# A change to a kernel

A Trainium2 kernel in raw Bass. Each change is traced through the code before it is run; then its result is given, and at the end why.

## The inputs

From the reference program:

~~~python
kernel_name = 'mk_sandwich_d1_jaxref_r8_8b87e7'
~~~

The reference program's inputs, by name, type and shape:

~~~text
L0_attn_hidden_states: float32 [2, 512, 512]
L0_attn_Wq_a: float32 [512, 192]
L0_attn_q_a_ln_w: float32 [192]
L0_attn_Wq_b: float32 [192, 6144]
L0_attn_Wkv_a: float32 [512, 128]
L0_attn_kv_a_ln_w: float32 [64]
L0_attn_Wkv_b: float32 [64, 8192]
L0_attn_Wo: float32 [4096, 512]
L0_ffn_w1q: float32 [1376, 128]
L0_ffn_a1: float32 [2, 512]
L0_ffn_b1: float32 [1376, 2]
L0_ffn_w3q: float32 [1376, 128]
L0_ffn_a3: float32 [2, 512]
L0_ffn_b3: float32 [1376, 2]
L0_ffn_w2q: float32 [512, 344]
L0_ffn_a2: float32 [2, 1376]
L0_ffn_b2: float32 [512, 2]
~~~

## The kernel

This version passes the check below. Parts that the changes do not touch are left out, as marked.

~~~python
import concourse.bass as bass
from concourse import mybir
import numpy as np
F32 = mybir.dt.float32
F32R = mybir.dt.float32r
ALU = mybir.AluOpType
ACT = mybir.ActivationFunctionType
AX = mybir.AxisListType
P = 128
BATCH, SEQ, D = 2, 512, 512
TOK = BATCH * SEQ
TB = TOK // P
QB = SEQ // P
DC = D // P
H, PAIRS = 32, 16
RQ, RKV = 192, 64
NOPE, ROPE, VD = 128, 64, 128
HR = ROPE // 2
LAT = RQ + RKV + ROPE
SCALE = float(NOPE + ROPE) ** -0.5
LN_EPS, RMS_EPS = 1e-5, 1e-6
BIG = 3.0e38
XB = 5
UNITS = 2 * QB
PU = BATCH * UNITS
HID, RANK = 1376, 2
FOLD = 4
W2C = HID // FOLD
RT = (W2C + P - 1) // P
RROWS = [min(P, W2C - P * r) for r in range(RT)]
SQ_COLS = 2 * 2 * P + 2 * RKV + 2 * 2 * ROPE
SV_COLS = 2 * RKV + 2 * D
LORA_SCALE = 0.5
CST_BYTES = 4 * (3 * SEQ + 8)
class Semaphores(dict):
    __getattr__ = dict.__getitem__
class Map:
    def __init__(self, nc, start, end):
        self.nc, self.at, self.end = nc, start, end
    def take(self, name, shape, dt=F32):
        t = self.nc.alloc_sbuf_tensor_at(name, shape, dt, offset=self.at)
        self.at += (4 * int(np.prod(shape[1:])) + 31) // 32 * 32
        assert self.at <= self.end, (name, self.at, self.end)
        return t
def build(nc, x_d, wa_d, lnw_d, cst_d, kcs_d, sq_d, sv_d, w13_d, bs_d, a13_d, a2_d, w2_d, b2_d, out_d):
    wvo_d = nc.dram_tensor("wvo_scratch", [PAIRS, P, D], F32, kind="Internal").ap()
    top = nc.sbuf_usable_end // 32 * 32
# ... lines 48 to 52 left out
    ot = keep.take("ot", [P, TB, PAIRS, P])
    late = keep.at
    mask = cst[:, 0:SEQ]
    cos1 = cst[:, SEQ:2 * SEQ]
    sin1 = cst[:, 2 * SEQ:3 * SEQ]
    eps = keep_eps
    eps_ln, eps_rms = eps[:, 0:1], eps[:, 1:2]
    att = Map(nc, late, top)
    ql_hi = att.take("ql_hi", [P, 2, TOK], F32R)
    ql_lo = att.take("ql_lo", [P, 2, TOK], F32R)
    sq = att.take("sq", [P, SQ_COLS])
    w1_hi = att.take("w1_hi", [P, 2, P], F32R)
    w1_lo = att.take("w1_lo", [P, 2, P], F32R)
    w2 = att.take("w2", [P, 2, P], F32R)
    kt_hi = att.take("kt_hi", [P, TOK], F32R)
    kt_lo = att.take("kt_lo", [P, TOK], F32R)
    kvn = att.take("kvn", [P, TB, P])
    sv = att.take("sv", [P, SV_COLS])
    qt_hi = att.take("qt_hi", [P, BATCH, 2, SEQ], F32R)
    qt_lo = att.take("qt_lo", [P, BATCH, 2, SEQ], F32R)
    small = att.take("small", [P, 64])
    early_end = att.at
    qrot = att.take("qrot", [P, 2, SEQ])
    qswp = att.take("qswp", [P, 2, SEQ])
    ss = att.take("ss", [P, 2, SEQ])
    pr = att.take("pr", [P, 4, SEQ])
    rb = att.take("rb", [P, QB, 2, RKV])
    rsb = att.take("rsb", [P, SEQ])
    vs = att.take("vs", [P, D])
    pt = att.take("pt", [P, 2, 2, QB, SEQ])
    negmax = small[:, 0:8]
    rsum = small[:, 8:24]
    rinv = small[:, 24:32]
    fir = Map(nc, start + 4 * P + 32 + CST_BYTES, late)
    xa = fir.take("xa", [P, TB, D])
    xn = fir.take("xn", [P, TB, D])
    xt_hi = fir.take("xt_hi", [P, 4, DC, P], F32R)
    xt_lo = fir.take("xt_lo", [P, 4, DC, P], F32R)
    qn = fir.take("qn", [P, TB, 2 * P])
    fi2 = Map(nc, early_end, top)
    wa = fi2.take("wa", [P, DC, LAT])
    wa_hi = fi2.take("wa_hi", [P, DC, LAT], F32R)
    wa_lo = fi2.take("wa_lo", [P, DC, LAT], F32R)
    lnw = fi2.take("lnw", [P, RQ + RKV])
    kcs = fi2.take("kcs", [P, QB, 2, ROPE])
    kra = fi2.take("kra", [P, TB, ROPE])
    krb = fi2.take("krb", [P, TB, ROPE])
    sqj = fi2.take("sqj", [P, 2, RQ])
    st1 = fi2.take("st1", [P, TB, 16])
    pro = Map(nc, late, top - 4 * 2 * PAIRS * D)
    wv_raw = pro.take("wv_raw", [P, 3, 2, D])
    o_s = pro.take("o_s", [P, 2, 2, PAIRS // 2, P], F32R)
    x1 = pro.take("x1", [P, TB, D])
    xn2 = pro.take("xn2", [P, D])
    fold = pro.take("fold", [P, P])
    xn2t = pro.take("xn2t", [P, DC, P])
    xft = pro.take("xft", [P, TOK])
    a13 = pro.take("a13", [P, DC, 96])
    lg = pro.take("lg", [P, TOK], F32R)
    lu = pro.take("lu", [P, TOK], F32R)
# ... lines 113 to 138 left out
    bank = [nc.alloc_psum_tensor(f"bank{i}", [P, 512], F32) for i in range(8)]
    def sems(phase, words):
        return Semaphores((n, nc.alloc_semaphore(f"{phase}_{n}")) for n in words.split())
    f = sems("first", """eps_set table_set stats_made_raw ident_zero ident_made wa_in lnw_in cst_in kcs_in stats_made std_made rstd_made xn_made
        x_turned xt_hi_made xt_split wa_hi_made wa_split lat_made squares_summed std_rms_made rstd_rms_made
        qn_made krot_parts kvn_made qk_turned qk_hi_made qk_split""")
    x_in = [nc.alloc_semaphore(f"x_in{t}") for t in range(TB)]
# ... lines 146 to 156 left out
    with block:
        @block.sync
        def _(sp):
            sp.dma_start(xa[:, 0, :], xb[0]).then_inc(x_in[0], 16)
            sp.dma_start(wa[:, :, :], wa_d).then_inc(f.wa_in, 16)
            for t in range(1, 4):
                sp.dma_start(xa[:, t, :], xb[t]).then_inc(x_in[t], 16)
            sp.dma_start(lnw[:, :], lnw_d).then_inc(f.lnw_in, 16)
            sp.dma_start(kcs[:, :, :, :], kcs_d).then_inc(f.kcs_in, 16)
            sp.dma_start(sq[:, :], sq_d[0]).then_inc(a.sq_in, 16)
            for t in range(4, TB):
                sp.dma_start(xa[:, t, :], xb[t]).then_inc(x_in[t], 16)
            sp.dma_start(cst[:, :], cst_d).then_inc(f.cst_in, 16)
            sp.dma_start(sv[:, :], sv_d[0]).then_inc(a.sv_in, 16)
            with nc.sync.Fori(0, PAIRS - 1) as p:
                sp.wait_ge(a.wq_split, p + 1)
                sp.dma_start(sq[:, :], sq_d[bass.ds(p + 1, 1)].rearrange("a p n -> p (a n)")).then_inc(a.sq_in, 16)
                sp.wait_ge(a.wvo_made, p + 1)
# ... lines 175 to 194 left out
            sp.dma_start(a2[:, :, :, :], a2_d).then_inc(g.a2_in, 16)
            sp.dma_start(wd[:, :, :], w2_d).then_inc(g.wd_in, 16)
            sp.dma_start(b2[:, :], b2_d).then_inc(g.b2_in, 16)
            for t in range(TB):
                sp.wait_ge(g.out_made, t + 1)
                sp.dma_start(ob[t], yo[:, t % 2, :]).then_inc(g.out_sent, 16)
                if t + 1 < TB:
                    sp.wait_ge(g.out_sent, 16 * (t + 1))
            sp.wait_ge(g.out_sent, 16 * TB)
        @block.gpsimd
        def _(pool):
            nc.gpsimd.memset(ident[:, :], 0.0).then_inc(f.ident_zero, 1)
            pool.wait_ge(f.ident_zero, 1)
            nc.gpsimd.affine_select(out=ident[:, :], in_=ident[:, :], compare_op=ALU.not_equal, fill=1.0,
                                    base=0, pattern=[[-1, P]], channel_multiplier=1).then_inc(f.ident_made, 1)
            for t in range(TB):
                pool.wait_ge(f.rstd_made, t + 1)
                nc.gpsimd.tensor_scalar(xn[:, t, :], xa[:, t, :], st1[:, t, 6:7], st1[:, t, 9:10],
                                        ALU.subtract, ALU.mult).then_inc(f.xn_made, 1)
                if t == 0:
                    pool.wait_ge(f.wa_hi_made, 1)
                    nc.gpsimd.tensor_tensor(wa_lo[:, :, :], wa[:, :, :], wa_hi[:, :, :].bitcast(F32), ALU.subtract)\
                      .then_inc(f.wa_split, 1)
            def add_rotated(gi, h, spread_before=None):
                if spread_before is not None:
                    pool.wait_ge(a.rb_made, spread_before)
                pool.wait_ge(a.q_rotated, gi + 1)
                nc.gpsimd.tensor_tensor(qrot[RKV:P, h, :], qrot[RKV:P, h, :], qswp[RKV:P, h, :], ALU.add)\
                  .then_inc(a.pe_added, 1)
            def spread(m, added, first=False):
                pool.wait_ge(a.pe_added, added)
                pool.wait_ge(a.rinv_made, m + 1)
                if not first:
                    pool.wait_ge(a.r_made, m)
                pool.wait_ge(f.kcs_in, 16)
                nc.gpsimd.tensor_copy(rb[:, :, :, :],
                                      rinv.rearrange("p (h i) -> p i h", h=2).unsqueeze(3).to_broadcast([P, QB, 2, RKV]))\
                  .then_inc(a.rb_made, 1)
            def body(p, first=False, last=False):
                for h in range(2):
                    add_rotated(4 * p + 2 + h, h, 2 * p if h == 0 and not first else None)
                spread(2 * p, 4 * p + 4, first)
                if not last:
                    for h in range(2):
                        add_rotated(4 * p + 4 + h, h, 2 * p + 1 if h == 0 else None)
                spread(2 * p + 1, 4 * p + (4 if last else 6))
# ... lines 241 to 246 left out
            for hf in range(2):
                for r in range(RT):
                    n = RROWS[r]
                    for k in range(1, FOLD):
                        pool.wait_ge(g.gu_made, 12 * hf + 4 * r + k + 1)
                        if (hf, r, k) != (0, 0, 1):
                            pool.wait_ge(g.fold_added, 3 * (3 * hf + r) + k - 1)
                        at = lambda q: (12 * hf + 4 * r + q) % 8
                        nc.gpsimd.tensor_tensor(fs[0:n, hf, r, :], gu[0:n, at(0), :] if k == 1 else fs[0:n, hf, r, :],
                                                gu[0:n, at(k), :], ALU.add).then_inc(g.fold_added, 1)
        @block.scalar
        def _(act):
            def lat_view(t):
                return bank[2 + t % 2]
            def weights_hi(w, first=False):
                act.wait_ge(a.wq_made, w + 1)
                if not first:
                    act.wait_ge(a.q_made, 4 * w)
                pv = bank[XB][:, 0:4 * RKV].rearrange("p (k h n) -> p k h n", k=2, h=2)
                rv = sq[:, SQ_COLS - 4 * ROPE:SQ_COLS].rearrange("p (k h n) -> p k h n", k=2, h=2)
                nc.scalar.activation(w1_hi[:, :, 0:RKV], pv[:, 0], ACT.Copy)
                nc.scalar.activation(w1_hi[:, :, RKV:P], rv[:, 0], ACT.Copy)
                nc.scalar.activation(w2[:, :, 0:RKV], pv[:, 1], ACT.Copy)
                nc.scalar.activation(w2[:, :, RKV:P], rv[:, 1], ACT.Copy).then_inc(a.wq_hi_made, 1)
            def query_hi(gi, b, h, s_done=None):
                act.wait_ge(a.pe_added, gi + 1)
                if s_done is not None:
                    act.wait_ge(a.s_made, s_done)
                nc.scalar.activation(qt_hi[:, b, h, :], qrot[:, h, :], ACT.Copy).then_inc(a.qt_hi_made, 1)
            def exponent(U, k, s_first=False, old=None):
                n = P * (k % QB + 1)
                act.wait_ge(a.s_masked, U + 1)
                if not s_first:
                    act.wait_ge(a.p_turned, U - 3)
                if old is not None:
                    act.wait_ge(a.rinv_made, old)
                nc.scalar.activation(pr[:, k % 4, 0:n], ss[:, k % 2, 0:n], ACT.Exp, bias=negmax[:, k % 8:k % 8 + 1],
                                     scale=-1.0, accum_out=rsum[:, k:k + 1]).then_inc(a.exp_made, 1)
            def move_p(U, k, old=None):
                i, h, b = k % QB, k // QB % 2, k // UNITS
                act.wait_ge(a.p_turned, U + 1)
                if old is not None:
                    act.wait_ge(a.o_made, old)
                nc.scalar.activation(pt[:, b, h, 0:i + 1, i * P:(i + 1) * P],
                                     bank[2 + k % 2][:, 0:(i + 1) * P].rearrange("p (j q) -> p j q", q=P),
                                     ACT.Copy).then_inc(a.p_moved, 1)
            def move_r(m, first=False):
                act.wait_ge(a.r_made, m + 1)
                if not first:
                    act.wait_ge(a.o_scaled, m)
                nc.scalar.activation(rsb[:, :], bank[XB][:, :], ACT.Copy).then_inc(a.r_moved, 1)
            def split_weights(k):
                act.wait_ge((c.wv_in0, c.wv_in1, c.wv_in2)[k % 3], 16 * (k // 3 + 1))
                for q in (2 * k, 2 * k + 1):
                    last = nc.scalar.activation(wv[:, PAIRS - 1 - q, 0, :], wv_raw[:, k % 3, q % 2, :], ACT.Copy)
                last.then_inc(c.wv_hi_made, 1)
            def split_output(t, hh):
                if t:
                    act.wait_ge(c.o_used, 2 * t + hh - 1)
                if hh:
                    act.wait_ge(a.o_scaled, 2 * PAIRS - (1 if t < QB else 0))
                nc.scalar.activation(o_s[:, hh, 0, :, :], ot[:, t, 8 * hh:8 * hh + 8, :], ACT.Copy)\
                  .then_inc(c.o_hi_made, 1)
            def lora_hi(u):
                act.wait_ge(c.lp_made, u + 1)
                nc.scalar.activation(lg[0:96, u * P:(u + 1) * P], bank[4][0:96, 0:P], ACT.Copy,
                                     scale=cst[0:96, 3 * SEQ:3 * SEQ + 1])
                nc.scalar.activation(lu[0:96, u * P:(u + 1) * P], bank[4][0:96, 0:P], ACT.Copy,
                                     scale=cst[0:96, 3 * SEQ + 1:3 * SEQ + 2]).then_inc(c.lp_hi_made, 1)
            def body(p, first=False, last=False):
                for k in range(PU):
                    if last and k in (9, 10, 11):
                        split_weights(k - 9)
                    if last and k == 13:
                        split_output(0, 0)
                    move_p(PU * p + k, k, 2 * p - 1 + k // UNITS if k % UNITS == 0 and not first else None)
                    n = k + 2
                    if n < PU:
                        exponent(PU * p + n, n, first and n < 4, 2 * p if n == UNITS and not first else None)
                    elif not last:
                        exponent(PU * p + n, n - PU, False, 2 * p + 1 if n == PU else None)
                    if k == 1 and not last:
                        weights_hi(p + 1)
                    if k in (2, 4):
                        h = (k - 2) // 2
                        query_hi(4 * p + 2 + h, 1, h, None if first else PU * (p - 1) + UNITS + QB * (h + 1))
                    if k in (10, 12) and not last:
                        h = (k - 10) // 2
                        query_hi(4 * p + 4 + h, 0, h, PU * p + QB * (h + 1))
                    if k == 5 and not first:
                        move_r(2 * p - 1)
                    if k == 12:
                        move_r(2 * p, first)
                    if k == 9:
                        act.wait_ge(a.wvo_made, p + 1)
                        if not first:
                            act.wait_ge(a.wvo_out, 16 * p)
                        nc.scalar.activation(vs[:, :], bank[XB][:, :], ACT.Copy).then_inc(a.wvo_moved, 1)
            act.wait_ge(f.eps_set, 1)
            nc.scalar.activation(eps[:, 2:3], eps_ln, ACT.Sqrt).then_inc(f.table_set, 1)
            for t in range(TB + 4):
                if t < TB:
                    act.wait_ge(f.stats_made, t + 1)
                    nc.scalar.activation(st1[:, t, 8:9], st1[:, t, 7:8], ACT.Sqrt, bias=eps_ln).then_inc(f.std_made, 1)
                if t == 0:
                    act.wait_ge(f.wa_in, 16)
                    nc.scalar.activation(wa_hi[:, :, :], wa[:, :, :], ACT.Copy).then_inc(f.wa_hi_made, 1)
                if 0 <= t - 1 < TB:
                    u = t - 1
                    act.wait_ge(f.x_turned, u + 1)
                    if u >= 4:
                        act.wait_ge(f.lat_made, u - 3)
                    nc.scalar.activation(xt_hi[:, u % 4, :, :], bank[u % 2][:, :].rearrange("p (c n) -> p c n", c=DC),
                                         ACT.Copy).then_inc(f.xt_hi_made, 1)
                if 0 <= t - 2 < TB:
                    u = t - 2
                    act.wait_ge(f.lat_made, u + 1)
                    nc.scalar.activation(sqj[:, 0, :], lat_view(u)[:, 0:RQ], ACT.Square, scale=RQ ** -0.5,
                                         accum_out=st1[:, u, 10:11]).then_inc(f.squares_summed, 1)
                    nc.scalar.activation(sqj[:, 1, 0:RKV], lat_view(u)[:, RQ:RQ + RKV], ACT.Square, scale=RKV ** -0.5,
                                         accum_out=st1[:, u, 11:12]).then_inc(f.squares_summed, 1)
                    act.wait_ge(f.squares_summed, 2 * (u + 1))
                    nc.scalar.activation(st1[:, u, 12:14], st1[:, u, 10:12], ACT.Sqrt, bias=eps_rms)\
                      .then_inc(f.std_rms_made, 1)
                if 0 <= t - 4 < TB:
                    u = t - 4
                    tq = bank[4]
                    act.wait_ge(f.qk_turned, u + 1)
                    nc.scalar.activation(ql_hi[:, :, u * P:(u + 1) * P],
                                         tq[:, 0:2 * P].rearrange("p (c n) -> p c n", c=2), ACT.Copy)
                    nc.scalar.activation(kt_hi[:, u * P:(u + 1) * P], tq[:, 2 * P:3 * P], ACT.Copy)\
                      .then_inc(f.qk_hi_made, 1)
                if t == 4:
                    weights_hi(0, first=True)
                if t == TB + 3:
                    query_hi(0, 0, 0)
            query_hi(1, 0, 1)
            exponent(0, 0, True)
            exponent(1, 1, True)
            body(0, first=True)
            with nc.scalar.Fori(1, PAIRS - 1) as p:
                body(p)
            body(PAIRS - 1, last=True)
            act.wait_ge(a.o_made, 2 * PAIRS)
            split_weights(3)
            move_r(2 * PAIRS - 1)
            for k in range(4, PAIRS // 2):
                if k == PAIRS // 2 - 1:
                    act.wait_ge(a.o_scaled, 2 * PAIRS)
                split_weights(k)
            for t in range(TB + 2):
                if t < TB:
                    split_output(t, 1)
                if 0 <= t - 2:
                    u = t - 2
                    act.wait_ge(c.y_turned, u + 1)
                    if u:
                        act.wait_ge(c.lp_made, u)
                    nc.scalar.activation(xn2t[:, :, :], bank[2][:, :].rearrange("p (c n) -> p c n", c=DC), ACT.Copy)
                    nc.scalar.activation(xft[:, u * P:(u + 1) * P], bank[3][:, 0:P], ACT.Copy).then_inc(c.xt2_moved, 1)
                if 0 <= t - 1 < TB:
                    u = t - 1
# ... lines 409 to 425 left out
                if t in (4, 5):
                    nc.scalar.activation(w13_hi[:, t - 4, :], w13[:, t - 4, :], ACT.Copy).then_inc(g.w_hi_made, 1)
                if t == 6:
                    act.wait_ge(c.o_split, 10)
                    act.wait_ge(c.bs_in, 16)
                    nc.scalar.activation(bs_s[:, :], bs[:, :], ACT.Copy).then_inc(g.bs_hi_made, 1)
                    nc.scalar.activation(xf_hi[:, 0:SEQ], xft[:, 0:SEQ], ACT.Copy).then_inc(g.xf_hi_made, 1)
            lora_hi(TB - 2)
            def down_hi(hf, r):
                n = RROWS[r]
                act.wait_ge(g.fold_added, 3 * (3 * hf + r + 1))
                nc.scalar.activation(fs_hi[0:n, hf, r, :], fs[0:n, hf, r, :], ACT.Copy).then_inc(g.fs_hi_made, 1)
            for hf in range(2):
                for n in range(12):
# ... lines 440 to 445 left out
                    if G == 1:
                        lora_hi(TB - 1)
                        nc.scalar.activation(xf_hi[:, SEQ:TOK], xft[:, SEQ:TOK], ACT.Copy).then_inc(g.xf_hi_made, 1)
                    if G == 5:
                        act.wait_ge(g.wd_in, 16)
                        nc.scalar.activation(wd_hi[:, :, :], wd[:, :, :], ACT.Copy).then_inc(g.wd_hi_made, 1)
                    if n in (7, 11):
                        down_hi(hf, n // FOLD - 1)
                down_hi(hf, RT - 1)
                act.wait_ge(g.la_made, RT * (hf + 1))
                nc.scalar.activation(l2[:, hf, :], bank[3][:, :], ACT.Copy, scale=LORA_SCALE).then_inc(g.l2_made, 1)
            for t in range(TB):
                act.wait_ge(g.dve_step, 5 * t + 2)
                nc.scalar.activation(st3[:, t % 2, 8:9], st3[:, t % 2, 7:8], ACT.Sqrt, bias=eps_ln)\
                  .then_inc(g.std_made, 1)
                act.wait_ge(g.dve_step, 5 * t + 4)
                nc.scalar.activation(z2[:, t % 2, :], bank[t % 2][:, :], ACT.Identity, scale=st3[:, t % 2, 9:10],
                                     bias=st3[:, t % 2, 10:11]).then_inc(g.z_made, 1)
        @block.vector
        def _(dve):
            def weights_lo(w):
                dve.wait_ge(a.wq_hi_made, w + 1)
                pv = bank[XB][:, 0:4 * RKV].rearrange("p (k h n) -> p k h n", k=2, h=2)
                rv = sq[:, SQ_COLS - 4 * ROPE:SQ_COLS].rearrange("p (k h n) -> p k h n", k=2, h=2)
                for cols, src in ((slice(0, RKV), pv), (slice(RKV, P), rv)):
                    nc.vector.tensor_tensor(w1_lo[:, :, cols], src[:, 0], w1_hi[:, :, cols].bitcast(F32), ALU.subtract)
                    last = nc.vector.tensor_tensor(w2[64:P, :, cols], src[64:P, 1], w2[64:P, :, cols].bitcast(F32),
                                                   ALU.subtract)
                last.then_inc(a.wq_split, 1)
            def rotate_swapped(gi, h, first=False):
                dve.wait_ge(a.q_made, gi + 1)
                if not first:
                    dve.wait_ge(a.pe_added, gi - 1)
                G = bank[6 + h]
                nc.vector.tensor_tensor(qswp[64:96, h, :], G[96:128, :], sin1[96:128, :], ALU.mult)
                nc.vector.tensor_tensor(qswp[96:128, h, :], G[64:96, :], sin1[64:96, :], ALU.mult)
            def rotate_own(gi, h, first=False):
                if not first:
                    dve.wait_ge(a.qt_split, gi - 1)
                nc.vector.tensor_tensor(qrot[:, h, :], bank[6 + h][:, :], cos1, ALU.mult).then_inc(a.q_rotated, 1)
            def query_lo(gi, b, h):
                dve.wait_ge(a.qt_hi_made, gi + 1)
                nc.vector.tensor_tensor(qt_lo[:, b, h, :], qrot[:, h, :], qt_hi[:, b, h, :].bitcast(F32), ALU.subtract)\
                  .then_inc(a.qt_split, 1)
            def mask_and_max(U, k, first=False):
                n = P * (k % QB + 1)
                dve.wait_ge(a.s_made, U + 1)
                if not first:
                    dve.wait_ge(a.exp_made, U - 1)
                dve.wait_ge(f.cst_in, 16)
                nc.vector.tensor_tensor_reduce(out=ss[:, k % 2, 0:n], in0=bank[k % 2][:, 0:n], in1=mask[:, SEQ - n:SEQ],
                                               scale=-SCALE, scalar=3.4e38, op0=ALU.add, op1=ALU.min,
                                               accum_out=negmax[:, k % 8:k % 8 + 1]).then_inc(a.s_masked, 1)
            def invert(m, b, first=False):
                dve.wait_ge(a.exp_made, UNITS * (m + 1))
                if not first:
                    dve.wait_ge(a.rb_made, m)
                nc.vector.reciprocal(rinv, rsum[:, UNITS * b:UNITS * (b + 1)]).then_inc(a.rinv_made, 1)
            def scale_o(m, p, b):
                dve.wait_ge(a.r_moved, m + 1)
                dve.wait_ge(a.o_made, m + 1)
                nc.vector.tensor_tensor(ot[:, b * QB:(b + 1) * QB, bass.ds(p, 1), :].rearrange("p t a n -> p t (a n)"),
                                        bank[4][:, :].rearrange("p (t n) -> p t n", t=QB),
                                        rsb[:, :].rearrange("p (t n) -> p t n", t=QB), ALU.mult).then_inc(a.o_scaled, 1)
            def split_weights(k):
                dve.wait_ge(c.wv_hi_made, k + 1)
                for q in (2 * k, 2 * k + 1):
                    last = nc.vector.tensor_tensor(wv[:, PAIRS - 1 - q, 1, :], wv_raw[:, k % 3, q % 2, :],
                                                   wv[:, PAIRS - 1 - q, 0, :].bitcast(F32), ALU.subtract)
                last.then_inc(c.wv_split, 1)
            def split_output(t, hh):
                dve.wait_ge(c.o_hi_made, 2 * t + hh + 1)
                nc.vector.tensor_tensor(o_s[:, hh, 1, :, :], ot[:, t, 8 * hh:8 * hh + 8, :],
                                        o_s[:, hh, 0, :, :].bitcast(F32), ALU.subtract).then_inc(c.o_split, 1)
            def lora_lo(u):
                dve.wait_ge(c.lp_hi_made, u + 1)
# ... lines 522 to 527 left out
            def body(p, first=False, last=False):
                for k in range(PU):
                    if last and k in (10, 11, 12):
                        split_weights(k - 10)
                    if last and k == 14:
                        split_output(0, 0)
                    n = k + 2
                    if n < PU or not last:
                        mask_and_max(PU * p + n, n % PU)
                    if k == 2 and not last:
                        weights_lo(p + 1)
                    b, r, gi = (1, k, 4 * p + 2) if k < UNITS else (0, k - UNITS, 4 * p + 4)
                    if k < UNITS or not last:
                        if r == 1:
                            rotate_swapped(gi + 1, 1)
                        if r in (0, 2):
                            rotate_own(gi + r // 2, r // 2)
                        if r in (3, 5):
                            query_lo(gi + r // 2 - 1, b, r // 2 - 1)
                        if r == 7 and not last:
                            rotate_swapped(gi + 2, 0)
                    if k == 6 and not first:
                        scale_o(2 * p - 1, p - 1, 1)
                    if k == 13:
                        scale_o(2 * p, p, 0)
                    if k == 7:
                        invert(2 * p, 0, first)
                    if k == 15:
                        invert(2 * p + 1, 1)
            nc.vector.memset(eps_ln, LN_EPS)
            nc.vector.memset(eps_rms, RMS_EPS).then_inc(f.eps_set, 1)
            for t in range(TB + 5):
                if t < TB:
                    dve.wait_ge(x_in[t], 16)
                    nc.vector.bn_stats(st1[:, t, 0:6], xa[:, t, :]).then_inc(f.stats_made_raw, 1)
                    dve.wait_ge(f.stats_made_raw, t + 1)
                    nc.vector.bn_aggr(st1[:, t, 6:8], st1[:, t, 0:6]).then_inc(f.stats_made, 1)
                if 0 <= t - 1 < TB:
                    u = t - 1
                    dve.wait_ge(f.std_made, u + 1)
                    nc.vector.reciprocal(st1[:, u, 9:10], st1[:, u, 8:9]).then_inc(f.rstd_made, 1)
                if 0 <= t - 2 < TB:
                    u = t - 2
                    dve.wait_ge(f.xt_hi_made, u + 1)
                    nc.vector.tensor_tensor(xt_lo[:, u % 4, :, :], bank[u % 2][:, :].rearrange("p (c n) -> p c n", c=DC),
                                            xt_hi[:, u % 4, :, :].bitcast(F32), ALU.subtract).then_inc(f.xt_split, 1)
                if 0 <= t - 3 < TB:
                    u = t - 3
                    lat, q = bank[2 + u % 2], u % QB
                    if u == 0:
                        dve.wait_ge(f.lnw_in, 16)
                        dve.wait_ge(f.kcs_in, 16)
                    dve.wait_ge(f.std_rms_made, u + 1)
                    nc.vector.reciprocal(st1[:, u, 14:16], st1[:, u, 12:14]).then_inc(f.rstd_rms_made, 1)
                    nc.vector.tensor_tensor(kra[:, u, :], lat[:, RQ + RKV:LAT], kcs[:, q, 0, :], ALU.mult)\
                      .then_inc(f.krot_parts, 1)
                    nc.vector.tensor_tensor(krb[:, u, 0:HR], lat[:, LAT - HR:LAT], kcs[:, q, 1, 0:HR], ALU.mult)\
                      .then_inc(f.krot_parts, 1)
                    nc.vector.tensor_tensor(krb[:, u, HR:ROPE], lat[:, RQ + RKV:LAT - HR], kcs[:, q, 1, HR:ROPE],
                                            ALU.mult).then_inc(f.krot_parts, 1)
                    dve.wait_ge(f.rstd_rms_made, u + 1)
                    rq, rc = st1[:, u, 14:15], st1[:, u, 15:16]
                    nc.vector.scalar_tensor_tensor(qn[:, u, 0:RQ], lat[:, 0:RQ], rq, lnw[:, 0:RQ], ALU.mult, ALU.mult)
                    nc.vector.scalar_tensor_tensor(qn[:, u, RQ:2 * P], lat[:, P:RQ], rq, lnw[:, P:RQ], ALU.mult, ALU.mult)\
                      .then_inc(f.qn_made, 1)
                    nc.vector.scalar_tensor_tensor(kvn[:, u, 0:RKV], lat[:, RQ:RQ + RKV], rc, lnw[:, RQ:RQ + RKV],
                                                   ALU.mult, ALU.mult)
                    dve.wait_ge(f.krot_parts, 3 * (u + 1))
                    nc.vector.tensor_tensor(kvn[:, u, RKV:P], kra[:, u, :], krb[:, u, :], ALU.add).then_inc(f.kvn_made, 1)
                if 0 <= t - 5 < TB:
                    u = t - 5
                    tq = bank[4]
                    dve.wait_ge(f.qk_hi_made, u + 1)
                    nc.vector.tensor_tensor(ql_lo[:, :, u * P:(u + 1) * P],
                                            tq[:, 0:2 * P].rearrange("p (c n) -> p c n", c=2),
                                            ql_hi[:, :, u * P:(u + 1) * P].bitcast(F32), ALU.subtract)
                    nc.vector.tensor_tensor(kt_lo[:, u * P:(u + 1) * P], tq[:, 2 * P:3 * P],
                                            kt_hi[:, u * P:(u + 1) * P].bitcast(F32), ALU.subtract)\
                      .then_inc(f.qk_split, 1)
                if t == 4:
                    weights_lo(0)
                if t == 9:
                    dve.wait_ge(f.cst_in, 16)
                if t in (10, 11):
                    rotate_swapped(t - 10, t - 10, first=True)
                    rotate_own(t - 10, t - 10, first=True)
                if t == TB + 4:
                    query_lo(0, 0, 0)
            query_lo(1, 0, 1)
            rotate_swapped(2, 0)
            mask_and_max(0, 0, first=True)
            mask_and_max(1, 1, first=True)
            body(0, first=True)
            with nc.vector.Fori(1, PAIRS - 1) as p:
                body(p)
            body(PAIRS - 1, last=True)
            split_weights(3)
            scale_o(2 * PAIRS - 1, PAIRS - 1, 1)
            steps = [0]
            def step(ins, sem):
                steps[0] += 1
                ins.then_inc(sem, 1)
                dve.wait_ge(sem, steps[0])
            def statistics(st, src, sem):
                step(nc.vector.bn_stats(st[:, 0:6], src), sem)
                step(nc.vector.bn_aggr(st[:, 6:8], st[:, 0:6]), sem)
            for k in range(4, PAIRS // 2):
                split_weights(k)
            for t in range(TB + 2):
# ... lines 637 to 641 left out
                if 0 <= t - 1 < TB:
# ... lines 643 to 652 left out
                    dve.wait_ge(c.std2_made, u + 1)
                    nc.vector.reciprocal(st2[:, 11:12], st2[:, 8:9]).then_inc(c.rstd2_made, 1)
                    dve.wait_ge(c.rstd2_made, u + 1)
                    nc.vector.tensor_scalar(xn2[:, :], x1[:, u, :], st2[:, 6:7], st2[:, 11:12],
                                            ALU.subtract, ALU.mult).then_inc(c.xn2_made, 1)
                    dve.wait_ge(c.xn2_made, u + 1)
                    if u:
# ... lines 660 to 666 left out
                if t in (4, 5):
                    dve.wait_ge(g.w_hi_made, t - 3)
                    nc.vector.tensor_tensor(w13_lo[:, t - 4, :], w13[:, t - 4, :], w13_hi[:, t - 4, :].bitcast(F32),
                                            ALU.subtract).then_inc(g.w_split, 1)
                if t == 6:
                    dve.wait_ge(g.bs_hi_made, 1)
# ... lines 673 to 678 left out
            def down_lo(hf, r):
                n = RROWS[r]
                dve.wait_ge(g.fs_hi_made, 3 * hf + r + 1)
                nc.vector.tensor_tensor(fs_lo[0:n, hf, r, :], fs[0:n, hf, r, :], fs_hi[0:n, hf, r, :].bitcast(F32),
                                        ALU.subtract).then_inc(g.fs_split, 1)
            for hf in range(2):
                for n in range(12):
# ... lines 686 to 691 left out
                    nc.vector.tensor_tensor(gu[0:rows, G % 8, :], bank[(7, 2)[G % 2]][0:rows, :], sg[0:rows, G % 2, :],
                                            ALU.mult).then_inc(g.gu_made, 1)
                    if G == 2:
                        lora_lo(TB - 1)
                        dve.wait_ge(g.xf_hi_made, 2)
                        nc.vector.tensor_tensor(xf_lo[:, SEQ:TOK], xft[:, SEQ:TOK], xf_hi[:, SEQ:TOK].bitcast(F32),
                                                ALU.subtract).then_inc(g.xf_split, 1)
                    if G == 6:
                        dve.wait_ge(g.wd_hi_made, 1)
# ... lines 701 to 707 left out
            for t in range(TB):
                st = st3[:, t % 2, :]
                dve.wait_ge(g.y_made, t + 1)
                statistics(st, bank[t % 2][:, :], g.dve_step)
                dve.wait_ge(g.std_made, t + 1)
                step(nc.vector.reciprocal(st[:, 9:10], st[:, 8:9]), g.dve_step)
                step(nc.vector.tensor_scalar(st[:, 10:11], st[:, 6:7], st[:, 9:10], -1.0, ALU.mult, ALU.mult), g.dve_step)
# ... lines 715 to 720 left out
        def _(pe):
            def three(out, w_hi, w_lo, x_hi, x_lo, start, stop):
                nc.tensor.matmul(out, w_hi, x_hi, start=start, stop=False)
                nc.tensor.matmul(out, w_hi, x_lo, start=False, stop=False)
                return nc.tensor.matmul(out, w_lo, x_hi, start=False, stop=stop)
            def absorb_query(w):
                pe.wait_ge(a.sq_in, 16 * (w + 1))
                for k in range(2):
                    for h in range(2):
                        last = nc.tensor.matmul(bank[XB][:, (2 * k + h) * RKV:(2 * k + h + 1) * RKV],
                                                sq[:, (2 * h + k) * P:(2 * h + k + 1) * P],
                                                sq[:, 4 * P + h * RKV:4 * P + (h + 1) * RKV], start=True, stop=True)
                last.then_inc(a.wq_made, 1)
            def query(gi, b, h, w=None, first=False):
                if w is not None:
                    pe.wait_ge(a.wq_split, w + 1)
                if not first:
                    pe.wait_ge(a.q_rotated, gi - 1)
                out, tok = bank[6 + h][:, :], slice(b * SEQ, (b + 1) * SEQ)
                three(out, w1_hi[:, h, :], w1_lo[:, h, :], ql_hi[:, 0, tok], ql_lo[:, 0, tok], True, False)
                nc.tensor.matmul(out, w2[:, h, :], ql_hi[:, 1, tok], start=False, stop=False)
                nc.tensor.matmul(out, w2[:, h, :], ql_lo[:, 1, tok], start=False, stop=True).then_inc(a.q_made, 1)
            def scores(U, k, gi, first=False):
                i, h, b = k % QB, k // QB % 2, k // UNITS
                if i == 0:
                    pe.wait_ge(a.qt_split, gi + 1)
                if not first:
                    pe.wait_ge(a.s_masked, U - 1)
                keys = slice(b * SEQ, b * SEQ + (i + 1) * P)
                three(bank[k % 2][:, 0:(i + 1) * P], qt_hi[:, b, h, i * P:(i + 1) * P], qt_lo[:, b, h, i * P:(i + 1) * P],
                      kt_hi[:, keys], kt_lo[:, keys], True, True).then_inc(a.s_made, 1)
            def turn_p(U, k, first=False):
                pe.wait_ge(a.exp_made, U + 1)
# ... lines 754 to 771 left out
            def turn_r(m):
                pe.wait_ge(a.rb_made, m + 1)
                for i in range(QB):
                    last = nc.tensor.transpose(bank[XB][:, i * P:(i + 1) * P], rb[:, i, :, :].rearrange("p h n -> p (h n)"),
                                               ident[:, :])
                last.then_inc(a.r_made, 1)
            def absorb_output(p):
                pe.wait_ge(a.sv_in, 16 * (p + 1))
                for h in range(2):
                    last = nc.tensor.matmul(bank[XB][RKV * h:RKV * (h + 1), :], sv[:, h * RKV:(h + 1) * RKV],
                                            sv[:, 2 * RKV + h * D:2 * RKV + (h + 1) * D], start=True, stop=True)
                last.then_inc(a.wvo_made, 1)
            def body(p, first=False, last=False):
                for k in range(PU):
                    n = k + 2
                    if n < PU:
                        scores(PU * p + n, n, 4 * p + n // QB)
                    elif not last:
                        scores(PU * p + n, n - PU, 4 * p + 4)
                    if k == 0 and not last:
                        if not first:
                            pe.wait_ge(a.r_moved, 2 * p - 1)
                        absorb_query(p + 1)
                    if k == 1 and not first:
                        output(2 * p - 1, 1, [0])
                    if k == 2 and not first:
                        output(2 * p - 1, 1, [1, 2, 3])
                    if k == 4 and not first:
                        if last:
                            pe.wait_ge(a.r_moved, 2 * p - 1)
                        else:
                            pe.wait_ge(a.wq_split, p + 2)
                        turn_r(2 * p - 1)
                    if k == 8:
                        if first:
                            pe.wait_ge(a.wq_split, p + 2)
                        else:
                            pe.wait_ge(a.r_moved, 2 * p)
                        absorb_output(p)
                    if k in (6, 7) and not last:
                        query(4 * p + 4 + k - 6, 0, k - 6, p + 1)
                    if k == 9:
                        output(2 * p, 0, [0], first)
                    if k == 10:
                        output(2 * p, 0, [1, 2, 3])
                    if k == 11:
                        pe.wait_ge(a.wvo_moved, p + 1)
                        turn_r(2 * p)
                    if k in (14, 15) and not last:
                        query(4 * p + 6 + k - 14, 1, k - 14)
                    turn_p(PU * p + k, k, first and k < 2)
            pe.wait_ge(f.ident_made, 1)
            for t in range(TB + 4):
                if 0 <= t - 1 < TB:
                    u = t - 1
                    pe.wait_ge(f.xn_made, u + 1)
                    if u >= 2:
                        pe.wait_ge(f.xt_split, u - 1)
                    for k in range(DC):
                        last = nc.tensor.transpose(bank[u % 2][:, k * P:(k + 1) * P], xn[:, u, k * P:(k + 1) * P],
                                                   ident[:, :])
                    last.then_inc(f.x_turned, 1)
                if 0 <= t - 2 < TB:
                    u = t - 2
                    pe.wait_ge(f.wa_split, 1)
                    pe.wait_ge(f.xt_split, u + 1)
                    if u >= 2:
                        pe.wait_ge(f.kvn_made, u - 1)
                    for k in range(DC):
                        last = three(bank[2 + u % 2][:, 0:LAT], xt_hi[:, u % 4, k, :], xt_lo[:, u % 4, k, :],
                                     wa_hi[:, k, :], wa_lo[:, k, :], k == 0, k == DC - 1)
                    last.then_inc(f.lat_made, 1)
                if 0 <= t - 4 < TB:
                    u = t - 4
                    tq = bank[4]
                    pe.wait_ge(f.qn_made, u + 1)
                    pe.wait_ge(f.kvn_made, u + 1)
                    if u >= 1:
                        pe.wait_ge(f.qk_split, u)
                    nc.tensor.transpose(tq[:, 0:P], qn[:, u, 0:P], ident[:, :])
                    nc.tensor.transpose(tq[:, P:2 * P], qn[:, u, P:2 * P], ident[:, :])
                    nc.tensor.transpose(tq[:, 2 * P:3 * P], kvn[:, u, :], ident[:, :]).then_inc(f.qk_turned, 1)
                if t == 3:
                    absorb_query(0)
                if t == 9:
                    pe.wait_ge(f.qk_split, QB)
                    for h in range(2):
                        query(h, 0, h, 0 if h == 0 else None, first=True)
            pe.wait_ge(f.qk_split, TB)
            for h in range(2):
                query(2 + h, 1, h)
            scores(0, 0, 0, first=True)
            scores(1, 1, 0, first=True)
            body(0, first=True)
            with nc.tensor.Fori(1, PAIRS - 1) as p:
                body(p)
            body(PAIRS - 1, last=True)
            output(2 * PAIRS - 1, 1, [0, 1, 2, 3])
            def project(t, hh):
                pe.wait_ge(c.o_split, 2 * t + hh + 1)
                if t >= 2 and hh == 0:
                    pe.wait_ge(c.z_made, t - 1)
                for k in range(PAIRS // 2):
                    q = 8 * hh + k
                    if t == 0 and k % 2 == 0:
                        pe.wait_ge(c.wv_split, q // 2 + 1)
                    last = three(bank[t % 2][:, :], o_s[:, hh, 0, k, :], o_s[:, hh, 1, k, :],
                                 wv[:, PAIRS - 1 - q, 0, :], wv[:, PAIRS - 1 - q, 1, :], q == 0, q == PAIRS - 1)
# ... lines 880 to 883 left out
            def turn_y(u):
                pe.wait_ge(c.fold_made, u + 1)
                if u:
                    pe.wait_ge(c.xt2_moved, u)
                for k in range(DC):
                    nc.tensor.transpose(bank[2][:, k * P:(k + 1) * P], xn2[:, k * P:(k + 1) * P], ident[:, :])
                nc.tensor.transpose(bank[3][:, 0:P], fold[:, :], ident[:, :]).then_inc(c.y_turned, 1)
# ... lines 891 to 910 left out
            def gate_or_up(which, G, n, hf):
                r, k = n // FOLD, n % FOLD
                rows, j, tok = RROWS[r], k * W2C + r * P, slice(hf * SEQ, (hf + 1) * SEQ)
                out = bank[5 + G % 2 if which == 0 else (7, 2)[G % 2]][0:rows, :]
                three(out, w13_hi[:, which, j:j + rows], w13_lo[:, which, j:j + rows], xf_hi[:, tok], xf_lo[:, tok],
                      True, False)
                return nc.tensor.matmul(out, bs_s[:, j:j + rows], (lg, lu)[which][0:96, tok], start=False, stop=True)
# ... lines 918 to 931 left out
            for hf in range(2):
                for n in range(12):
                    G = 12 * hf + n
# ... lines 935 to 966 left out
def kernel(**inputs):
    import concourse.bacc as bacc
    from concourse.bass_utils import run_bass_kernel_spmd
    I = {k.removeprefix("L0_"): np.asarray(v) for k, v in inputs.items()}
# ... lines 971 to 973 left out
    def put(shape, *parts):
        a = np.zeros(shape, f32)
        for at, v in parts:
            a[at] = v
        return a
    wkv_a = np.concatenate([I["attn_Wkv_a"][:, :RKV], I["attn_Wkv_a"][:, RKV:][:, evens_odds]], 1)
    wa = np.concatenate([I["attn_Wq_a"], wkv_a], 1).reshape(DC, P, LAT).transpose(1, 0, 2)
# ... lines 981 to 1019 left out
    args = [nc.dram_tensor(k, v.shape, F32, kind="ExternalInput").ap() for k, v in arrays.items()]
    out = nc.dram_tensor("out", x.shape, F32, kind="ExternalOutput").ap()
# ... lines 1022 to 1025 left out
~~~

## The check

Each version is built for the chip and then run in the instruction-level simulator with its race detector on. The run must end, and the outputs must be finite and agree with the reference within bounds. A version can fail by a data race, a semaphore race, a deadlock, NaN or inf, wrong values, a read of memory that it has not written, or a refusal by the build. The simulator fills memory that was never written with NaN and refuses most reads of bytes that still belong to an earlier tile.

## Change 1, to the kernel above

~~~diff
--- before.py
+++ after.py
@@ -21,6 +21,7 @@
 LN_EPS, RMS_EPS = 1e-5, 1e-6
 BIG = 3.0e38
 XB = 5
+TQ = (4, XB)
 UNITS = 2 * QB
 PU = BATCH * UNITS
 HID, RANK = 1376, 2
@@ -207,14 +208,10 @@
             pool.wait_ge(f.ident_zero, 1)
             nc.gpsimd.affine_select(out=ident[:, :], in_=ident[:, :], compare_op=ALU.not_equal, fill=1.0,
                                     base=0, pattern=[[-1, P]], channel_multiplier=1).then_inc(f.ident_made, 1)
-            for t in range(TB):
-                pool.wait_ge(f.rstd_made, t + 1)
-                nc.gpsimd.tensor_scalar(xn[:, t, :], xa[:, t, :], st1[:, t, 6:7], st1[:, t, 9:10],
-                                        ALU.subtract, ALU.mult).then_inc(f.xn_made, 1)
-                if t == 0:
-                    pool.wait_ge(f.wa_hi_made, 1)
-                    nc.gpsimd.tensor_tensor(wa_lo[:, :, :], wa[:, :, :], wa_hi[:, :, :].bitcast(F32), ALU.subtract)\
-                      .then_inc(f.wa_split, 1)
+            for k in range(DC):
+                pool.wait_ge(f.wa_hi_made, k + 1)
+                nc.gpsimd.tensor_tensor(wa_lo[:, k, :], wa[:, k, :], wa_hi[:, k, :].bitcast(F32), ALU.subtract)\
+                  .then_inc(f.wa_split, 1)
             def add_rotated(gi, h, spread_before=None):
                 if spread_before is not None:
                     pool.wait_ge(a.rb_made, spread_before)
@@ -350,16 +347,10 @@
                     nc.scalar.activation(st1[:, t, 8:9], st1[:, t, 7:8], ACT.Sqrt, bias=eps_ln).then_inc(f.std_made, 1)
                 if t == 0:
                     act.wait_ge(f.wa_in, 16)
-                    nc.scalar.activation(wa_hi[:, :, :], wa[:, :, :], ACT.Copy).then_inc(f.wa_hi_made, 1)
-                if 0 <= t - 1 < TB:
-                    u = t - 1
-                    act.wait_ge(f.x_turned, u + 1)
-                    if u >= 4:
-                        act.wait_ge(f.lat_made, u - 3)
-                    nc.scalar.activation(xt_hi[:, u % 4, :, :], bank[u % 2][:, :].rearrange("p (c n) -> p c n", c=DC),
-                                         ACT.Copy).then_inc(f.xt_hi_made, 1)
-                if 0 <= t - 2 < TB:
-                    u = t - 2
+                    for k in range(DC):
+                        nc.scalar.activation(wa_hi[:, k, :], wa[:, k, :], ACT.Copy).then_inc(f.wa_hi_made, 1)
+                if 0 <= t - 3 < TB:
+                    u = t - 3
                     act.wait_ge(f.lat_made, u + 1)
                     nc.scalar.activation(sqj[:, 0, :], lat_view(u)[:, 0:RQ], ACT.Square, scale=RQ ** -0.5,
                                          accum_out=st1[:, u, 10:11]).then_inc(f.squares_summed, 1)
@@ -368,9 +359,16 @@
                     act.wait_ge(f.squares_summed, 2 * (u + 1))
                     nc.scalar.activation(st1[:, u, 12:14], st1[:, u, 10:12], ACT.Sqrt, bias=eps_rms)\
                       .then_inc(f.std_rms_made, 1)
+                if 0 <= t - 1 < TB:
+                    u = t - 1
+                    act.wait_ge(f.x_turned, u + 1)
+                    if u >= 4:
+                        act.wait_ge(f.lat_made, u - 3)
+                    nc.scalar.activation(xt_hi[:, u % 4, :, :], bank[u % 2][:, :].rearrange("p (c n) -> p c n", c=DC),
+                                         ACT.Copy).then_inc(f.xt_hi_made, 1)
                 if 0 <= t - 4 < TB:
                     u = t - 4
-                    tq = bank[4]
+                    tq = bank[TQ[u % 2]]
                     act.wait_ge(f.qk_turned, u + 1)
                     nc.scalar.activation(ql_hi[:, :, u * P:(u + 1) * P],
                                          tq[:, 0:2 * P].rearrange("p (c n) -> p c n", c=2), ACT.Copy)
@@ -378,9 +376,8 @@
                       .then_inc(f.qk_hi_made, 1)
                 if t == 4:
                     weights_hi(0, first=True)
-                if t == TB + 3:
-                    query_hi(0, 0, 0)
-            query_hi(1, 0, 1)
+                if t in (TB + 2, TB + 3):
+                    query_hi(t - TB - 2, 0, t - TB - 2)
             exponent(0, 0, True)
             exponent(1, 1, True)
             body(0, first=True)
@@ -556,16 +553,19 @@
                         invert(2 * p + 1, 1)
             nc.vector.memset(eps_ln, LN_EPS)
             nc.vector.memset(eps_rms, RMS_EPS).then_inc(f.eps_set, 1)
-            for t in range(TB + 5):
+            for t in range(TB + 4):
+                if 0 <= t - 1 < TB:
+                    u = t - 1
+                    dve.wait_ge(f.std_made, u + 1)
+                    nc.vector.reciprocal(st1[:, u, 9:10], st1[:, u, 8:9]).then_inc(f.rstd_made, 1)
+                    dve.wait_ge(f.rstd_made, u + 1)
+                    nc.vector.tensor_scalar(xn[:, u, :], xa[:, u, :], st1[:, u, 6:7], st1[:, u, 9:10],
+                                            ALU.subtract, ALU.mult).then_inc(f.xn_made, 1)
                 if t < TB:
                     dve.wait_ge(x_in[t], 16)
                     nc.vector.bn_stats(st1[:, t, 0:6], xa[:, t, :]).then_inc(f.stats_made_raw, 1)
                     dve.wait_ge(f.stats_made_raw, t + 1)
                     nc.vector.bn_aggr(st1[:, t, 6:8], st1[:, t, 0:6]).then_inc(f.stats_made, 1)
-                if 0 <= t - 1 < TB:
-                    u = t - 1
-                    dve.wait_ge(f.std_made, u + 1)
-                    nc.vector.reciprocal(st1[:, u, 9:10], st1[:, u, 8:9]).then_inc(f.rstd_made, 1)
                 if 0 <= t - 2 < TB:
                     u = t - 2
                     dve.wait_ge(f.xt_hi_made, u + 1)
@@ -594,9 +594,11 @@
                                                    ALU.mult, ALU.mult)
                     dve.wait_ge(f.krot_parts, 3 * (u + 1))
                     nc.vector.tensor_tensor(kvn[:, u, RKV:P], kra[:, u, :], krb[:, u, :], ALU.add).then_inc(f.kvn_made, 1)
-                if 0 <= t - 5 < TB:
-                    u = t - 5
-                    tq = bank[4]
+                if t == 4:
+                    weights_lo(0)
+                if 0 <= t - 4 < TB:
+                    u = t - 4
+                    tq = bank[TQ[u % 2]]
                     dve.wait_ge(f.qk_hi_made, u + 1)
                     nc.vector.tensor_tensor(ql_lo[:, :, u * P:(u + 1) * P],
                                             tq[:, 0:2 * P].rearrange("p (c n) -> p c n", c=2),
@@ -604,19 +606,16 @@
                     nc.vector.tensor_tensor(kt_lo[:, u * P:(u + 1) * P], tq[:, 2 * P:3 * P],
                                             kt_hi[:, u * P:(u + 1) * P].bitcast(F32), ALU.subtract)\
                       .then_inc(f.qk_split, 1)
-                if t == 4:
-                    weights_lo(0)
-                if t == 9:
+                if t == TB:
                     dve.wait_ge(f.cst_in, 16)
-                if t in (10, 11):
-                    rotate_swapped(t - 10, t - 10, first=True)
-                    rotate_own(t - 10, t - 10, first=True)
-                if t == TB + 4:
-                    query_lo(0, 0, 0)
-            query_lo(1, 0, 1)
-            rotate_swapped(2, 0)
+                if t in (TB, TB + 1):
+                    rotate_swapped(t - TB, t - TB, first=True)
+                    rotate_own(t - TB, t - TB, first=True)
+                if t in (TB + 2, TB + 3):
+                    query_lo(t - TB - 2, 0, t - TB - 2)
             mask_and_max(0, 0, first=True)
             mask_and_max(1, 1, first=True)
+            rotate_swapped(2, 0)
             body(0, first=True)
             with nc.vector.Fori(1, PAIRS - 1) as p:
                 body(p)
@@ -833,35 +832,38 @@
                     last.then_inc(f.x_turned, 1)
                 if 0 <= t - 2 < TB:
                     u = t - 2
-                    pe.wait_ge(f.wa_split, 1)
                     pe.wait_ge(f.xt_split, u + 1)
                     if u >= 2:
                         pe.wait_ge(f.kvn_made, u - 1)
                     for k in range(DC):
+                        if u == 0:
+                            pe.wait_ge(f.wa_split, k + 1)
                         last = three(bank[2 + u % 2][:, 0:LAT], xt_hi[:, u % 4, k, :], xt_lo[:, u % 4, k, :],
                                      wa_hi[:, k, :], wa_lo[:, k, :], k == 0, k == DC - 1)
                     last.then_inc(f.lat_made, 1)
                 if 0 <= t - 4 < TB:
                     u = t - 4
-                    tq = bank[4]
+                    tq = bank[TQ[u % 2]]
                     pe.wait_ge(f.qn_made, u + 1)
                     pe.wait_ge(f.kvn_made, u + 1)
-                    if u >= 1:
-                        pe.wait_ge(f.qk_split, u)
+                    if u == 1:
+                        pe.wait_ge(a.wq_split, 1)
+                    if u >= 2:
+                        pe.wait_ge(f.qk_split, u - 1)
                     nc.tensor.transpose(tq[:, 0:P], qn[:, u, 0:P], ident[:, :])
                     nc.tensor.transpose(tq[:, P:2 * P], qn[:, u, P:2 * P], ident[:, :])
                     nc.tensor.transpose(tq[:, 2 * P:3 * P], kvn[:, u, :], ident[:, :]).then_inc(f.qk_turned, 1)
                 if t == 3:
                     absorb_query(0)
-                if t == 9:
+                if t == TB:
                     pe.wait_ge(f.qk_split, QB)
                     for h in range(2):
                         query(h, 0, h, 0 if h == 0 else None, first=True)
+            scores(0, 0, 0, first=True)
+            scores(1, 1, 0, first=True)
             pe.wait_ge(f.qk_split, TB)
             for h in range(2):
                 query(2 + h, 1, h)
-            scores(0, 0, 0, first=True)
-            scores(1, 1, 0, first=True)
             body(0, first=True)
             with nc.tensor.Fori(1, PAIRS - 1) as p:
                 body(p)
~~~

### Trace

1. Hunks in order.
- New constant `TQ = (4, XB)`: banks 4 and 5 for the q/kv transposes.
- Pool: the `xn` loop goes. `wa_lo` is made in four slices, with `wa_hi_made` and `wa_split` counting to 4.
- Scalar: `wa_hi` is made in four slices. The squares of block u move to t = u+3 and stand before `xt_hi`. `tq` alternates banks. `query_hi(0)` and `query_hi(1)` run at t = 10, 11.
- Vector: the loop is `TB + 4`. `xn` is made here, before `bn_stats`. `weights_lo(0)` precedes the q/k split, now at u = t-4. The rotations run at t = 8, 9 instead of 10, 11, and `query_lo` at 10, 11. `rotate_swapped(2, 0)` follows the two masks.
- Tensor: per-slice `wa_split` waits, alternating `tq`, `wq_split` at u = 1, `qk_split` at u-1. `query(0)` and `query(1)` run at t = 8 instead of 9. The first two `scores` precede the `qk_split` TB wait.

2. Do the `wa` slices have consistent counts? Scalar makes slice k and increments to k+1; Pool waits k+1 and increments `wa_split` to k+1. Tensor at u = 0 waits 1, 2, 3, 4 before k = 0..3. Later blocks need no new wait. The counts agree, and slice `[:, k, :]` has 320 columns in both operands.

3. Does Vector's `xn` have its inputs? At u = 0 the reciprocal writes `st1[:, 0, 9:10]`, then `dve.wait_ge(f.rstd_made, u + 1)` stands before the `tensor_scalar` that uses it as a scalar. The Trainium skill's Vector engine page says a same-engine read of a fresh statistic is stale without a semaphore; this wait supplies one. Column 6 is covered by `std_made`, which follows `stats_made`. `x_in[u]` was waited on the same engine. Covered for u = 0, 4 and 7.

4. Bank 5: `absorb_query(0)` writes it at Tensor t = 3. Scalar reads it in `weights_hi` and Vector in `weights_lo` at t = 4, giving `wq_split` 1. Tensor's first odd block, u = 1 at t = 5, waits `wq_split` 1, and `wq_split` follows `wq_hi_made`. At u = 3 (t = 7) it waits `qk_split` 2, so block 1's readers are done. For u = 7 (t = 11) it waits 6. The next user, `absorb_query(1)` in `body(0)`, comes after `qk_split` 8. Bank 4 is likewise covered: u = 2 waits 1.

5. Can the loop deadlock? Vector t = 4 needs `xt_hi_made` 3 (Scalar t = 3), `std_rms_made` 2 (Scalar t = 4, from `lat_made` 2 at Tensor t = 3), then `wq_hi_made` 1 and `qk_hi_made` 1. Scalar gets the latter after `qk_turned` 1 at Tensor t = 4, which needs `kvn_made` 1 from Vector t = 3. Tensor t = 8 needs `qk_split` 4, from Vector t = 7. Vector t = 8 then takes `q_made` 1. Every wait points to an earlier position, and Scalar t = 8 needs only `lat_made` 6 and `x_turned` 8. Tensor's `x_turned` 8 at t = 8 needs `xn_made` 8 from early in Vector t = 8. No cycle appears.

6. The early `scores`: they write banks 0 and 1. Tensor's own wait for `xt_split` 8 at lat block 7 retires those banks' readers. The keys are tokens 0..127 and 0..255, blocks 0 and 1, covered by `qk_split` 4. `qt_split` 1 covers `qt`. This closes.

7. SBUF aliasing of the earlier rotations. `qrot` starts at `early_end`, and `fi2` starts there too. Offsets from `early_end`, in bytes per partition: `qrot` 0..4096, `qswp` 4096..8192, `ss` 8192..12288. In `fi2`, `wa` is 4*320*4 = 5120, so 0..5120; `wa_hi` is 5120..10240; `wa_lo` is 10240..15360. Thus `qswp` half h = 0 is 4096..6144, and its last 1024 bytes are `wa_hi[:, 0, 0:256]` on partitions 64..127.

8. Is `wa_hi` dead at Vector t = 8? Its last reader is Tensor's `three(... wa_hi[:, k, :] ...)` for u = 7, issued at t = 9. Formerly `query` stood at t = 9 after that block, so `q_made` implied that its reads were over. Now `query(0)` is at t = 8, after u = 6 only. Vector's `rotate_swapped(0, 0, first=True)` waits only `dve.wait_ge(a.q_made, gi + 1)`, value 1, and writes `qswp[64:96, 0, :]` and `qswp[96:128, 0, :]`. `cst_in` says nothing of block 7.

9. Which comes first, that write or block 7's read? Tensor block 7 needs `xt_split` 8. Vector issues the increment to 8 at t = 9, after the t = 8 rotations in its own strict FIFO queue. The chain is: `qswp` write, `xt_lo` for u = 7, `xt_split` 8, Tensor reads `wa_hi`. Lat block 6 precedes `q_made` in Tensor's order. So both neighbouring accesses are ordered around the write, and the overwrite is certain rather than racing.

10. What does block 7 then compute? For k = 0, `w_hi` is `xt_hi`, and the moving operand `wa_hi[:, 0, 0:256]` on partitions 64..127 now holds `bank[6]` times `sin1`: finite rotated products in place of weights. Contraction rows 64..127 of the first chunk are wrong for columns 0..255, which cover the 192 query latents and the 64 kv latents of tokens 896..1023. RMS scaling does not restore them. The kv latents and queries of the last block of batch 1 feed its attention, so those output rows differ.

11. Does `rotate_own(0)` or the h = 1 pair add a race? `qrot` h = 0 is 0..2048, inside `wa`, whose readers ended with `wa_split` 4. `qswp` h = 1 is 6144..8192 in `wa_hi`, written at Vector t = 9 after `qk_hi_made` 6. That needs `qk_turned` 6, issued by Tensor after lat block 7 at t = 9. MATMULs complete in program order by the Trainium skill's TensorE page, so that write comes after the reads. Only the h = 0 write does damage. `ss` and `pr` are written after `s_made`, behind block 7.

12. Could this show as NaN or as a refused read? The bytes are written and finite, and the maps alias by fixed offsets, which the passing code already uses. The synchronisation contains a consistent order, so a race report is less likely than wrong numbers. Left-out lines (`kernel`, `output`, `turn_p`, `project` and the lora helpers) do not bear on this overlap. The forecast is finite wrong values in the last token block of batch 1, certain on every schedule, with a race report as the lesser possibility.

Verdict before the run: it gives wrong values (chance of passing: 4 in 100).

### Result

The version read memory that it had not written, or went out of bounds.

~~~text
RuntimeError: Attempt to read data for sbuf tensor wa_hi_80 (id: 37) accessed memory that's potentially conflicting with
  - qswp_67 (line 42, 
~~~

## Trying a fix

Steps 7 to 9 found this fault. The refused read of `wa_hi_80` (id 37) is Tensor's block 7, and `qswp_67` is the buffer written over it; "line 42" belongs to `qswp_67`, and the message is cut after it. The repair must put the h = 0 `rotate_swapped` write after block 7's reads.

~~~diff
--- before.py
+++ after.py
@@ -609,7 +609,7 @@
                 if t == TB:
                     dve.wait_ge(f.cst_in, 16)
-                if t in (TB, TB + 1):
-                    rotate_swapped(t - TB, t - TB, first=True)
-                    rotate_own(t - TB, t - TB, first=True)
+                if t in (TB + 1, TB + 2):
+                    rotate_swapped(t - TB - 1, t - TB - 1, first=True)
+                    rotate_own(t - TB - 1, t - TB - 1, first=True)
                 if t in (TB + 2, TB + 3):
                     query_lo(t - TB - 2, 0, t - TB - 2)
~~~

The rotations move to Vector t = 9 and 10, still earlier than the original 10 and 11. At t = 9 Vector has passed `qk_hi_made` 6, which follows `qk_turned` 6 and so block 7's matmuls. At t = 10 rotation 1 comes before `query_lo(0)`, while `query_hi(0)` needs only rotation 0, so no cycle appears. Counts and space stay the same. A second fault hidden in the reordered prologue is the remaining risk. Chance of passing: 90 in 100.

The patched version passed the check.

The pass confirms that the new order is accepted. It does not test the deadlock argument on every schedule, and the patched version was not run on a chip. The patch cures the fault and gives up one iteration of the earlier rotations. The cause's "must put the h = 0 `rotate_swapped` write after block 7's reads" is too strong: placing `fi2` beyond `qswp` would also separate the bytes, given room.

## Why change 1 failed

The deciding rule is the check's refusal of a read of bytes that belong to another tile; the message shows that it holds also when semaphores order write and read. Before the change, `query(0)` followed the last latent projection in Tensor's order, so `q_made` 1 protected `wa_hi`. A chip would be harmed too (not run): the projection would use rotated products as weights.

The trace in hindsight. Steps 7 to 9 reached the real overlap. The forecast went wrong in step 12, which says "the maps alias by fixed offsets, which the passing code already uses". It took such aliasing to let any read through and to leave only wrong numbers to find. Aliasing passes this read check where the new tensor writes the shared bytes before it reads them and they are neither read nor written under the old name after that. Here the old name is still read, so the run stops before any output is compared.

Step 10's wrong values are what a machine without that check would likely give (not run). The race report that step 12 kept as a lesser possibility did not come first, which agrees with step 9. Step 5 is too short where it says that Scalar t = 8 "needs only `lat_made` 6 and `x_turned` 8": its u = 4 part also waits for `qk_turned` 5, which Tensor gives at t = 8, so the finding of no deadlock stands. The patched version's pass showed no second fault.

To carry over. When a change issues a phase's first writes earlier, list the older tensors placed at the same offsets and find each one's last read. If that read comes after the write under the old name and takes in bytes that then belong to the new tensor, this check refuses it at the read in most cases, even when semaphores order the two.
